# A change to a kernel

A Trainium2 kernel in raw Bass. Each change is traced through the code before it is run; then its result is given, and at the end why.

## The inputs

The reference program's inputs, by name, type and shape:

~~~text
x: float32 [32, 32, 512]
ctx_1024: float32 [32, 257, 512]
mask_1x1xSxS2_ik0: int32 [1, 1, 32, 257]
L0_xattn_Wq: float32 [512, 512]
L0_xattn_bq: float32 [512]
L0_xattn_Wk: float32 [512, 512]
L0_xattn_bk: float32 [512]
L0_xattn_Wv: float32 [512, 512]
L0_xattn_bv: float32 [512]
L0_xattn_Wo: float32 [512, 512]
L0_xattn_bo: float32 [512]
L0_attn_Wq: float32 [512, 512]
L0_attn_bq: float32 [512]
L0_attn_Wk: float32 [512, 512]
L0_attn_bk: float32 [512]
L0_attn_Wv: float32 [512, 512]
L0_attn_bv: float32 [512]
L0_ffn_W1: float32 [8, 512, 2048]
L0_ffn_W2: float32 [8, 2048, 512]
L0_ffn_Wg: float32 [512, 8]
L0_ffn_bg: float32 [8]
~~~

## The kernel

This version passes the check below. Parts that the changes do not touch are left out, as marked.

~~~python
from contextlib import ExitStack
from itertools import count
import concourse.bass as bass
from concourse import mybir
F32 = mybir.dt.float32
F16 = mybir.dt.float16
I32 = mybir.dt.int32
U32 = mybir.dt.uint32
ALU = mybir.AluOpType
ACT = mybir.ActivationFunctionType
AX_X = mybir.AxisListType.X
P = 128
B, S, D = 32, 32, 512
# ... lines 14 to 16 left out
KC = D // P
HC = P // DK
T = B * S
NT = T // P
# ... lines 21 to 24 left out
HALF_SUM_STEPS = {2: 0, 5: 1, 8: 2}
LAST_ROWS = 4 * PB * (D // P)
LM = 256
# ... lines 28 to 33 stand in the diff
CAPS = (160, 160, 160, 160, 136, 112, 136, 120)
STATIC = 2
RANK_AT = (0, 1, 2, 3, 4, 7, 5, 6)
PARTS = [2 if cap > P else 1 for cap in CAPS]
LEAN = PARTS.count(1)
ROUNDS = 1 - (min(CAPS) - T) // CAP
PIECES = 8
NF = D // 2
HT = NT // 2
EPS = 1e-5
SX = 2.0 ** 8
SW = 2.0 ** 12
# ... lines 46 to 49 left out
SF = 2.0 ** 8
SG = 2.0 ** 6
# ... lines 52 to 55 left out
def perceiver_block(nc, i, out):
    ctx = ExitStack()
    with ctx:
# ... lines 59 to 62 left out
        banks = [ctx.enter_context(nc.psum_tensor(f"bank{n}", [P, 512], F32)) for n in range(8)]
        BA, BB, BC, BD, BE, BF, BG, BH = banks
        PROJ_BANKS = (BA, BB, BE)
        SCORE_BANKS = (BC, BD, BF, BH)
# ... lines 67 to 92 left out
            def take(self, shape, dt, parts=P):
                v = view(self.at, shape, dt, parts)
                self.at += -(-size(shape, dt) // 32) * 32
                assert self.at <= self.end, (self.at, self.end)
                return v
        keep = Region(0, 28 * KB)
        x_tok = keep.take([NT, D], F32)
# ... lines 100 to 106 left out
        var_eps = keep.take([NT], F32)
        minus_half = keep.take([NT], F32)
        shift = keep.take([NT], F32)
        rstd = keep.take([NT], F32)
        score_sums = keep.take([PAIRS], F32)
        sums_scaled = keep.take([PAIRS], F32)
        recip = keep.take([PAIRS], F32)
        bk_scaled = keep.take([KC], F32)
# ... lines 115 to 121 stand in the diff
        slot_iota = keep.take([CAP], F32)
        tri16 = keep.take([P], F16)
        ones16 = keep.take([P], F16)
        wg_stage = keep.take([KC, E], F32)
        wg_hl = [keep.take([KC, E], F16) for _ in range(2)]
        bg_bc = keep.take([E], F32)
# ... lines 128 to 132 left out
        logits, is_max, score, slot_of = (keep.take([NT, E], F32) for _ in range(4))
# ... lines 134 to 139 left out
        counts, expert_rank, sorted_counts, order_f = (keep.take([E], F32) for _ in range(4))
        order = keep.take([E], I32)
        place, pair_table = (keep.take([E, E], F32) for _ in range(2))
        ids_table = keep.take([E, 2, E], F32)
        ids_sum = keep.take([E, 2], F32)
        ids_by_expert = [keep.take([E, 2], F32), keep.take([E, 2], F32, parts=CB), keep.take([E, 2], F32)]
        token_cap = keep.take([NT], F32)
        more_rounds = keep.take([1], I32)
# ... lines 148 to 156 stand in the diff
        wk_off = xa.at
        wk = [xa.take([KC, D], F16) for _ in range(2)]
        wv = [xa.take([KC, D], F16) for _ in range(2)]
        wo_off = xa.at
        wo = [xa.take([KC, D], F16) for _ in range(2)]
        attT = [xa.take([KC, T], F16) for _ in range(2)]
        lnT = attT
        stage_off = xa.at
        ctx_stage = [xa.take([KC, PB * LM], F32) for _ in range(2)]
# ... lines 166 to 220 left out
        spec = [[fa.take([KC, D], F32) for _ in range(2)] for _ in range(3)]
# ... lines 222 to 248 left out
        l2_f = xhat1
        l2_hl = [[view(wk_off + (half * 2 + n) * 4 * KB, [HT, D], F16) for n in range(2)] for half in range(2)]
        def l2_tile(n, t):
            return l2_hl[t // HT][n][:, t % HT]
# ... lines 253 to 262 left out
        vlast_stored vl_landed last_zero last_f32 last_f16 p_last_ready pt_landed0 pt_landed1
        fill_ready first_hi first_lo bv_hi bv_lo bk_done ln_var ln_rstd ln_out tr_ps tr_hi tr_free w_hi w_lo bq_done q_ps q_f32 q_hi q_lo ctxl_split last_ps last_hi last_lo
        x_biased proj_ps proj_hi proj_free split_hi split_lo s_ps s_free exp_done
# ... lines 266 to 272 stand in the diff
        def proj_bank(n):
            return PROJ_BANKS[n % 3]
        pv_rows = BG[:].rearrange("p (c b h q) -> p c b h q", b=PB, c=KC, h=2)
# ... lines 276 to 282 left out
        def ln1T_tile(n, t):
            return ln1T[t // HT][n][:, :, t % HT * P:(t % HT + 1) * P]
# ... lines 285 to 288 left out
        def _(sp):
# ... lines 290 to 293 left out
            sp.dma_start(x_tok[:, 0:2], i["x_t"][:, 0:2]).then_inc(s["x_landed0"], 16)
            sp.dma_start(x_tok[:, 2:HT], i["x_t"][:, 2:HT]).then_inc(s["x_landed1"], 16)
# ... lines 296 to 303 left out
            sp.dma_start(x_tok[:, HT:NT], i["x_t"][:, HT:NT]).then_inc(s["x_landed2"], 16)
            sp.dma_start(ctxl_stage, i["ctx_last"]).then_inc(s["ctxl_landed"], 16)
            sp.dma_start(ab_stage, i["ab"]).then_inc(s["ab_landed"], 16)
# ... lines 307 to 335 left out
            for m in range(STEPS):
# ... lines 337 to 339 left out
                if m == 1:
# ... lines 341 to 343 left out
                    for src, dst in ((i["slot_iota"], slot_iota), (i["tri16"], tri16), (i["ones16"], ones16),
# ... lines 345 to 348 left out
                        sp.dma_start(dst, src).then_inc(s["gate_landed"], 16)
# ... lines 350 to 368 left out
            for k in range(PIECES - 1):
                sp.wait_ge(s["e_lo"], from_zero(k - 3))
# ... lines 371 to 383 stand in the diff
                if k == 4:
                    sp.wait_ge(s["l2_stored"], 64)
                    sp.wait_ge(s["xs_done"], 2)
                load_piece(1, 1, k)
            def expert_pieces(n, at):
                e = sp.value_load(order[0:1, bass.ds(at, 1)], min_val=0, max_val=E - 1)
                for k in range(PIECES):
                    sp.wait_ge(s["e_lo"], n * PIECES + (k - 7))
                    load_piece(n, e, k)
            sp.wait_ge(s["routed"], 1)
# ... lines 394 to 402 left out
        def _(pool):
            g = nc.gpsimd
            def power(n):
                ts = slice(LN_GROUPS[n][0], LN_GROUPS[n][-1] + 1)
                pool.wait_ge(s["ln_var"], n + 1)
                g.tensor_tensor(rstd[:, ts], var_eps[:, ts], minus_half[:, ts], ALU.pow).then_inc(s["ln_rstd"], 1)
# ... lines 409 to 424 left out
            def last_keys(m, b):
# ... lines 426 to 428 left out
                g.tensor_tensor(p_last_f[:, js], sm[:, js, LM], recip[:, js], ALU.mult).then_inc(s["last_f32"], 1)
# ... lines 430 to 511 left out
            def l2_lo(t):
                pool.wait_ge(s["l2_hi"], t + 1)
                g.tensor_tensor(l2_tile(1, t), l2_f[:, t, :], l2_tile(0, t), ALU.subtract).then_inc(s["l2_lo"], 1)
            for n in range(2, 5):
                power(n)
            pool.wait_ge(s["unbound"], 4)
            for t in LN_GROUPS[4]:
# ... lines 519 to 526 stand in the diff
            def scatter(n, e):
                for part in range(parts_of(n)):
                    if part == 0 and parts_of(n) == 2:
# ... lines 530 to 538 left out
            def gather_tokens(n, e):
                for part in range(parts_of(n)):
                    g.indirect_dma_start(out=x_rows[part], out_offset=None, in_=i["l2_dram"],
                                         in_offset=bass.IndirectOffsetOnAxis(ap=ids[part][:, e, 0:1].bitcast(U32), axis=0)
                                         ).then_inc(s["x_rows_landed"], 16)
            def expert(n, e):
                if e + 1 < E:
                    if is_first(n - e) and e + 1 == STATIC:
                        pool.wait_ge(s["ids_sorted"], 9)
                        pool.sem_inc(s["pool_waits"], 1)
                    pool.wait_ge(s["xt_ps"], n)
# ... lines 550 to 553 left out
                else:
                    pool.wait_ge(s["x2_stored"], 16)
# ... lines 556 to 559 left out
            def round_(r, first=False):
                if first:
                    pool.wait_ge(s["ids_done"], 1)
                else:
                    pool.wait_ge(s["ids_sorted"], r * 9 + 9)
# ... lines 565 to 570 left out
            pool.wait_ge(s["l2_stored"], 64)
            round_(0, True)
            pool.wait_ge(s["routed"], 1)
# ... lines 574 to 579 left out
        def _(act):
            a = nc.scalar
            def hi(dst, src, scale):
                return a.activation(dst, src, ACT.Copy, scale=scale)
# ... lines 584 to 602 left out
            def query(n):
# ... lines 604 to 606 left out
                a.activation(q_f[n % 2], Q_BANKS[n][:], ACT.Identity, bias=bq_scaled[:, c:c + 1],
                             scale=1.0 / SW).then_inc(s["q_f32"], 1)
            def exp(m, b):
                act.wait_ge(s["s_free"], m * PAIRS + KC + b * KC)
                for j in range(b * KC, b * KC + KC):
                    a.activation(sm[:, j, :], sm[:, j, :], ACT.Exp, bias=neg_max[:, j:j + 1],
                                 scale=-1.0, accum_out=score_sums[:, j:j + 1]
# ... lines 614 to 679 left out
            def step(st, par, landed, cur=True, nxt=True, mixing=None):
# ... lines 681 to 689 left out
                def v_hi(t):
                    if cur:
                        act.wait_ge(s["proj_ps"], n0 + 5 + t)
                        hi(v_hl[0][:, t, :], proj_bank(KC + t)[:], SX / SK).then_inc(s["proj_hi"], 1)
                    else:
                        fold_hi(8 + t)
                def attention_hi():
                    act.wait_ge(s["pv_ps"], st * 2)
                    hi(att_st[0], pv_rows, 1.0 / SP_).then_inc(s["pv_hi"], 1)
# ... lines 699 to 704 left out
                if nxt:
                    act.wait_ge(s[f"ctx_landed{1 - par}"], landed)
                    hi(ctx_hl[1 - par][0], ctx_stage[1 - par], SC).then_inc(s["split_hi"], 1)
# ... lines 708 to 711 left out
                if st - 2 in OUT_STEPS:
                    n = OUT_STEPS.index(st - 2)
                    act.wait_ge(s[f"wo_landed{n}"], 16)
                    hi(wo[0][:, 2 * n:2 * n + 2], wo_stage, SW).then_inc(s["w_hi"], 1)
# ... lines 716 to 730 left out
                    attention_hi()
            for st in range(1, STEPS - 1):
                step(st, st % 2, (st + 1) // 2 * 16 + 16 * (st % 2 == 0), mixing=mixing_of(st))
# ... lines 734 to 740 stand in the diff
                hi(w_hl[k][0], e_stage[at], SG if k < 4 else S2).then_inc(s["e_hi"], 1)
# ... lines 742 to 751 stand in the diff
                a.activation(l2T[:, t].rearrange("p h c x -> p (h c x)"), (BG, BH)[t % 2][:].bitcast(F16), ACT.Copy
                             ).then_inc(s["lt_done"], 1)
            for n, (m, c, half) in enumerate(SPEC_ORDER):
                if n == 6:
                    tokens_hi(ln1T_tile, NT, 1)
                act.wait_ge(s["spec_ps"], n + 1)
                a.activation(spec[m][half][:, c, :], (BC, BD)[n % 2][:], ACT.Identity,
                             bias=dft_bias[:, c, m:m + 1], scale=1.0 / (SX * SF)).then_inc(s["spec_done"], 1)
                if n in EARLY_PIECES:
                    piece_hi(0, EARLY_PIECES.index(n))
                if n == 18:
                    act.wait_ge(s["gate_landed"], 16 * 10)
                    hi(wg_hl[0], wg_stage, SG).then_inc(s["wg_split"], 1)
# ... lines 765 to 787 stand in the diff
                    act.wait_ge(s["h_ps"], n * 8 + k + 1)
                    act.wait_ge(s["h_lo"], from_zero(n * 8 + k - 3))
                    a.activation(hid_f[k % 4][:, :, slots],
                                 H_BANKS[k % 4][:, 0:2 * CAP].rearrange("p (c x) -> p c x", c=2)[:, :, slots],
                                 ACT.Gelu_apprx_tanh, scale=1.0 / (SX * SG)).then_inc(s["gelu_done"], 1)
                    act.wait_ge(s["gelu_done"], n * 8 + k + 1)
                    hi(hid_hl[0][:, 2 * k:2 * k + 2, slots], hid_f[k % 4][:, :, slots], SH).then_inc(s["h_hi"], 1)
# ... lines 795 to 817 left out
            act.wait_ge(s["routed"], 1)
# ... lines 819 to 825 left out
        def _(dve):
            v = nc.vector
            chain = count(1)
            def lo(dst, src, scale, h):
                return v.scalar_tensor_tensor(dst, src, scale, h, ALU.mult, ALU.subtract)
            def variances(ts, scale=1.0):
                for t in ts:
                    last = v.bn_aggr(mean_var[:, t, :], stats[:, t, :])
                last.then_inc(s["chain_dve"], 1)
                dve.wait_ge(s["chain_dve"], next(chain))
                v.tensor_scalar(var_eps[:, ts[0]:ts[-1] + 1], mean_var[:, ts[0]:ts[-1] + 1, 1], EPS, scale, ALU.add,
                                ALU.mult).then_inc(s["ln_var"], 1)
            def normalise(n, dst):
                dve.wait_ge(s["ln_rstd"], n + 1)
                for t in LN_GROUPS[n]:
                    v.tensor_scalar(dst[:, t, :], x_tok[:, t, :], mean_var[:, t, 0:1], rstd[:, t:t + 1],
                                    ALU.subtract, ALU.mult).then_inc(s["ln_out"], 1)
# ... lines 843 to 871 left out
            def scores(st, j):
                bank = SCORE_BANKS[j % 4]
# ... lines 874 to 980 left out
            def step(st, par, cur=True, nxt=True, mixing=None):
# ... lines 982 to 1012 left out
                if st - 2 in OUT_STEPS:
                    n = OUT_STEPS.index(st - 2)
                    dve.wait_ge(s["w_hi"], 3 + n)
                    lo(wo[1][:, 2 * n:2 * n + 2], wo_stage, SW, wo[0][:, 2 * n:2 * n + 2]).then_inc(s["w_lo"], 1)
# ... lines 1017 to 1045 left out
            def x1(t):
                dve.wait_ge(s["wo_ps"], t + 1)
                v.scalar_tensor_tensor(x_tok[:, t, :], (BE, BF, BA, BB)[t % 4][:], 1.0 / (SX * SW), x_tok[:, t, :],
                                       ALU.mult, ALU.add).then_inc(s["x1_done"], 1)
# ... lines 1050 to 1054 left out
            last.then_inc(s["chain_dve"], 1)
            dve.wait_ge(s["chain_dve"], next(chain))
            variances(LN_GROUPS[2])
            x1(HT)
            normalise(2, xhat1)
            x1(HT + 1)
            x1(HT + 2)
            tokens_lo(ln1T_tile, NT, range(HT))
            last = x1(HT + 3)
            last.then_inc(s["chain_dve"], 1)
# ... lines 1065 to 1070 stand in the diff
            rr, ii, ri, ir = (bind_sums[:, n] for n in range(4))
            a1, a2, b2 = (lhs_bind[:, n] for n in range(3))
            def bind(half, parity):
                bs = slice(half * (B // 2), (half + 1) * (B // 2))
                k_, v_ = (spec[m][half][:, 2 * parity:2 * parity + 2] for m in (1, 2))
                by_batch = prod.rearrange("p r (b q) -> p r b q", q=S)
                done = BIND_PRODUCTS[half][parity]
                dve.wait_ge(s["spec_done"], BIND_SPECTRA[half][parity])
                v.tensor_tensor(prod, k_, v_, ALU.mult).then_inc(s["products"], 1)
                dve.wait_ge(s["products"], done + 1)
                v.reduce_sum(bind_sums[:, 0:2, parity, bs], by_batch, AX_X).then_inc(s["products"], 1)
                dve.wait_ge(s["products"], done + 2)
                v.tensor_tensor(prod[:, 0], k_[:, 0], v_[:, 1], ALU.mult)
                v.tensor_tensor(prod[:, 1], k_[:, 1], v_[:, 0], ALU.mult).then_inc(s["products"], 1)
                dve.wait_ge(s["products"], done + 3)
                v.reduce_sum(bind_sums[:, 2:4, parity, bs], by_batch, AX_X).then_inc(s["products"], 1)
# ... lines 1087 to 1091 left out
                if parity == 0:
                    last.then_inc(s["chain_dve"], 1)
                    dve.wait_ge(s["chain_dve"], next(chain))
# ... lines 1095 to 1098 left out
                last.then_inc(s["chain_dve"], 1)
                dve.wait_ge(s["chain_dve"], next(chain))
            def unbind(half, parity):
# ... lines 1102 to 1107 left out
                dve.wait_ge(s["spec_done"], UNBIND_SPECTRA[half][parity])
# ... lines 1109 to 1112 left out
                for r in range(2):
                    dve.wait_ge(s["products"], UNBIND_PRODUCTS[half][parity] + 1 + r)
                    last = v.tensor_tensor(part(1, r), part(1, r), prod[:, r].rearrange("p (b q) -> p b q", q=S), ALU.add)
                last.then_inc(s["unbound"], 1)
                dve.wait_ge(s["unbound"], n + 1)
            def halves(t):
                return x_tok[:, t, :].rearrange("p (h n) -> p h n", h=2)
            def add_even(t):
                even = (BA, BB, BE, BF)[t % 4][:, 0:NF]
                return v.tensor_tensor(halves(t), halves(t), even.unsqueeze(1).broadcast_to((P, 2, NF)), ALU.add)
            def x2(t):
                both, odd = halves(t), (BA, BB, BE, BF)[t % 4][:, NF:D]
                dve.wait_ge(s["irfft_ps"], t + 1)
                if t not in EARLY_EVENS:
                    add_even(t).then_inc(s["chain_dve"], 1)
                    dve.wait_ge(s["chain_dve"], next(chain))
                v.tensor_tensor(both[:, 0], both[:, 0], odd, ALU.add)
# ... lines 1130 to 1138 stand in the diff
            unbind(0, 0)
            piece_lo(0, 1)
            bind(0, 1)
            unbind(0, 1)
            piece_lo(0, 2)
# ... lines 1144 to 1146 left out
            last.then_inc(s["chain_dve"], 1)
            dve.wait_ge(s["chain_dve"], next(chain))
            variances(LN_GROUPS[4], SX ** -2)
            dve.wait_ge(s["wg_split"], 1)
            lo(wg_hl[1], wg_stage, SG, wg_hl[0]).then_inc(s["wg_split"], 1)
            normalise(4, l2_f)
            bind(1, 1)
            unbind(1, 0)
            unbind(1, 1)
# ... lines 1156 to 1164 stand in the diff
                if n == 6:
# ... lines 1166 to 1188 stand in the diff
            v.tensor_tensor(is_max, logits, by_expert(top), ALU.is_equal).then_inc(s["chain_dve"], 1)
            dve.wait_ge(s["chain_dve"], next(chain))
            v.tensor_tensor(score, is_max, by_tile(rank_order), ALU.mult).then_inc(s["chain_dve"], 1)
            dve.wait_ge(s["chain_dve"], next(chain))
            v.reduce_max(top2, score, AX_X).then_inc(s["chain_dve"], 1)
            dve.wait_ge(s["chain_dve"], next(chain))
            v.tensor_tensor(onehot16, score, by_expert(top2), ALU.is_equal).then_inc(s["onehot_done"], 1)
            dve.wait_ge(s["onehot_done"], 1)
            v.tensor_tensor(own_ids, onehot16.unsqueeze(3).broadcast_to((P, NT, E, 2)),
                            tok_ids.unsqueeze(2).broadcast_to((P, NT, E, 2)), ALU.mult).then_inc(s["own_done"], 1)
            dve.wait_ge(s["rank_ps"], 1)
            v.scalar_tensor_tensor(slot_of, BD[:, 0:NT * E].rearrange("p (t e) -> p t e", e=E), 1.0, onehot16,
                                   ALU.add, ALU.mult).then_inc(s["chain_dve"], 1)
            dve.wait_ge(s["chain_dve"], next(chain))
            v.reduce_max(own_rank, slot_of, AX_X).then_inc(s["chain_dve"], 1)
            dve.wait_ge(s["chain_dve"], next(chain))
            def slots(rank):
                for half in range(2):
                    ts = slice(half * HT, (half + 1) * HT)
# ... lines 1208 to 1215 left out
            def gathered(n):
                slots = slice(0, caps_of(n))
                dve.wait_ge(s["xt_ps"], n)
# ... lines 1219 to 1226 left out
            def chained(op):
                op.then_inc(s["chain_dve"], 1)
                dve.wait_ge(s["chain_dve"], next(chain))
# ... lines 1230 to 1241 left out
                v.tensor_scalar(more_rounds, most, 0.0, None, ALU.is_gt).then_inc(s["routed"], 1)
            def sort_ids(r):
                at = STATIC if is_first(r) else 0
                dve.wait_ge(s["ids_taken"], r + 1)
                for n, (table, of) in enumerate(zip((ids[0], ids[1], quarter_ids), ids_by_expert)):
                    parts = CB if n == 1 else P
                    pairs = (parts, E - at, 2, E)
                    v.tensor_tensor(ids_table[0:parts, at:],
                                    of.rearrange("p e n -> p n e").unsqueeze(1).broadcast_to(pairs),
                                    place[0:parts, at:].unsqueeze(2).broadcast_to(pairs), ALU.mult
                                    ).then_inc(s["ids_sorted"], 1)
                    dve.wait_ge(s["ids_sorted"], r * 9 + (3 * n + 1))
                    v.reduce_sum(ids_sum[0:parts, at:], ids_table[0:parts, at:], AX_X).then_inc(s["ids_sorted"], 1)
                    dve.wait_ge(s["ids_sorted"], r * 9 + (3 * n + 2))
                    v.tensor_copy(table[:, at:], ids_sum[0:parts, at:]).then_inc(s["ids_sorted"], 1)
                    if n < 2:
                        dve.wait_ge(s["ids_sorted"], r * 9 + (3 * n + 3))
            def take_ids(r):
                dve.wait_ge(s["ids_ps"], r + 1)
# ... lines 1261 to 1271 left out
                numbers(ids_by_expert, E).then_inc(s["ids_taken"], 1)
# ... lines 1273 to 1285 left out
            def expert(n, prev=True, nxt=True, first=False):
                slots = slice(0, caps_of(n))
                if prev:
                    rows_out(n - 1)
                for k in range(FC // 2):
                    dve.wait_ge(s["h_hi"], n * 8 + k + 1)
                    v.scalar_tensor_tensor(hid_hl[1][:, 2 * k:2 * k + 2, slots], hid_f[k % 4][:, :, slots], SH,
                                           hid_hl[0][:, 2 * k:2 * k + 2, slots], ALU.mult, ALU.subtract
# ... lines 1294 to 1311 stand in the diff
                    for k in range(4, PIECES - 2):
                        piece_lo(n + 1, k)
            def round_(r, first):
                if first:
                    slots(slot_of[:, :, 0])
# ... lines 1317 to 1327 stand in the diff
                    sort_ids(r)
                    for k in range(PIECES - 2):
                        piece_lo(r * E, k)
                    gathered(r * E)
                expert(r * E, prev=False, first=first)
                if first:
# ... lines 1334 to 1341 left out
            dve.wait_ge(s["routed"], 1)
            with dve.If(dve.value_load(more_rounds[0:1, 0:1], min_val=0, max_val=1) > 0):
# ... lines 1344 to 1348 left out
                with dve.Fori(1, ROUNDS) as r:
                    v.tensor_scalar(own_rank, own_rank, -float(CAP), None, ALU.add).then_inc(s["ranks_moved"], 1)
# ... lines 1351 to 1354 left out
        def _(pe):
            m = nc.tensor
            def product(out_ap, pairs):
                pairs = list(pairs)
                for n, (w, x) in enumerate(pairs):
                    last = m.matmul(out_ap, w, x, start=(n == 0), stop=(n == len(pairs) - 1))
                return last
            def split_product(out_ap, w, x, wi, xi):
                return product(out_ap, [(u[wi(c)], z[xi(c)]) for c in range(KC) for u, z in hl_passes(w, x)])
            def transpose_tokens(base, src, half):
                for t in range(half * HT, (half + 1) * HT):
                    pe.wait_ge(s["ln_out"], base + t + 1)
# ... lines 1367 to 1544 left out
            step(STEPS, cur=False)
            def bias_spectra():
                pe.wait_ge(s["ab_split"], 3)
# ... lines 1548 to 1554 stand in the diff
            for t in range(NT):
                pe.wait_ge(s["att_copied"], (2 * t + 2) * (2 * HC))
                pe.wait_ge(s["x1_done"], from_zero(t - 3))
# ... lines 1558 to 1560 left out
                split_product((BE, BF, BA, BB)[t % 4][:], attT, wo,
                              lambda k: (slice(None), k, slice(t * P, (t + 1) * P)),
                              lambda k: (slice(None), k, slice(None))).then_inc(s["wo_ps"], 1)
                if t == NT - 2:
                    pe.wait_ge(s["abias_done"], 1)
# ... lines 1566 to 1569 left out
            def spectra(ns):
                for n in ns:
                    mm, c, half = SPEC_ORDER[n]
                    pe.wait_ge(s["spec_done"], from_zero(n - 1))
                    split_product((BC, BD)[n % 2][:], wf[mm], ln1T[half],
                                  lambda k: (slice(None), k, slice(c * P, (c + 1) * P)),
                                  lambda k: (slice(None), k, slice(None))).then_inc(s["spec_ps"], 1)
            def back(t, parity):
                pe.wait_ge(s["x2_done"], from_zero(t - 3))
                pe.wait_ge(s["unbound"], 2 * (t // HT) + parity + 1)
# ... lines 1580 to 1582 left out
            def gate_transpose(t):
                pe.wait_ge(s["l2_lo"], t + 1)
                pe.wait_ge(s["lt_done"], from_zero(t - 1))
                bank = (BG, BH)[t % 2][:].bitcast(F16)
                for n in range(2):
                    for c in range(KC):
                        slot = n * KC + c
                        last = m.transpose(bank[:, slot * P:(slot + 1) * P], l2_tile(n, t)[:, c * P:(c + 1) * P], ident16)
                last.then_inc(s["lt_ps"], 1)
            def gate(t):
                pe.wait_ge(s["lt_done"], t + 1)
                return product(BC[:, t * E:(t + 1) * E],
                               [(l2T[:, t, u, c, :], wg_hl[z][:, c, :]) for c in range(KC)
                                for u, z in ((0, 0), (0, 1), (1, 0))])
# ... lines 1597 to 1601 left out
            pe.wait_ge(s["idft_landed"], 16)
            for t in range(HT):
                for parity in range(2):
# ... lines 1605 to 1635 stand in the diff
                last = m.matmul(BD[:, (k + 1) * E:NT * E].rearrange("p (t e) -> p t e", e=E), ones16,
                                onehot16[:, k:k + 1, :].broadcast_to((P, NT - 1 - k, E)), start=False, stop=(k == NT - 2))
# ... lines 1638 to 1644 stand in the diff
                                        perm[:, t, :], start=(t == 0), stop=(t == NT - 1))
# ... lines 1646 to 1653 stand in the diff
                pe.wait_ge(s["own_done"], 1)
                pe.wait_ge(s["perm_done"], 2 * r + 4)
                product(BH[:, 0:2 * E], [(perm[:, t, 0:P], own_ids[:, t].rearrange("p e n -> p (e n)"))
                                         for t in range(NT)])
                for j in range(KC):
                    last = product(BH[j * CB:(j + 1) * CB, 2 * E:4 * E],
                                   [(perm[:, t, P:CAP], own_ids[:, t].rearrange("p e n -> p (e n)")) for t in range(NT)])
                last.then_inc(s["ids_ps"], 1)
            def token_transposes(n):
                pe.wait_ge(s["x_rows_landed"], rows_before(n + 1) - 16 * PARTS[0])
                for part, (lo_, hi_) in enumerate(((0, P), (P, CAP))[:parts_of(n)]):
                    for z in range(2):
                        bank = (BG, BH)[z][:].bitcast(F16)
# ... lines 1667 to 1670 left out
                last.then_inc(s["xt_ps"], 1)
# ... lines 1672 to 1742 left out
WAIT_FILLERS = (4, 5)
OUT_STEPS = (10, 12)
FILLERS = 11
LN_GROUPS = [range(HT), range(HT, NT)] * 2 + [range(HT), range(HT, HT + 2), range(HT + 2, NT)]
def host_constants():
# ... lines 1748 to 1758 left out
    hi = fs.astype(np.float16)
    dft16 = np.stack([hi, (fs - hi).astype(np.float16)])
    def chunks(a):
        return np.ascontiguousarray(a.reshape(KC, P, -1).swapaxes(0, 1))
    e, g = np.arange(P)[:, None], np.arange(h)[None, :]
    even, odd = 2 * np.pi * ((2 * e * np.arange(h + 1)) % D) / D, 2 * np.pi * ((e * (2 * g + 1)) % D) / D
    half = np.stack([np.concatenate([np.cos(even), -np.sin(even[:, 1:h])], 1),
                     np.concatenate([np.cos(odd), -np.sin(odd)], 1)], 1)
# ... lines 1767 to 1791 left out
def lay_out(x, ctx_1024, mask_1x1xSxS2_ik0, L0_xattn_Wq, L0_xattn_bq, L0_xattn_Wk, L0_xattn_bk, L0_xattn_Wv,
# ... lines 1793 to 1796 left out
    def chunks(w):
        return np.ascontiguousarray(a(w).reshape(KC, P, -1).swapaxes(0, 1))
# ... lines 1799 to 1806 left out
    last = c[:, LM].reshape(B, KC, P).transpose(2, 1, 0)
    zero = np.zeros_like(a(L0_attn_bq))
    return {
        "x_t": np.ascontiguousarray(a(x).reshape(NT, P, D).swapaxes(0, 1)),
        "ctx_t": np.ascontiguousarray(main), "ctx_last": np.ascontiguousarray(last),
        "mask": np.ascontiguousarray(a(mask_1x1xSxS2_ik0).reshape(S, L)),
        "wq_t": chunks(a(L0_xattn_Wq).T), "wk_t": chunks(a(L0_xattn_Wk).T), "wv_t": chunks(a(L0_xattn_Wv).T),
        "wo_t": chunks(a(L0_xattn_Wo).T),
        "bq": column(L0_xattn_bq), "bk": column(L0_xattn_bk), "bv": a(L0_xattn_bv).reshape(1, KC, P), "bo": a(L0_xattn_bo),
        "awt": np.stack([mirrored(a(w).T) for w in (L0_attn_Wq, L0_attn_Wk, L0_attn_Wv)]),
# ... lines 1817 to 1823 stand in the diff
    import concourse.bacc as bacc
    from concourse.bass_utils import run_bass_kernel_spmd
# ... lines 1826 to 1830 left out
    i["l2_dram"] = nc.dram_tensor("l2_dram", (T, 2 * D), F16, kind="Internal").ap()
    i["x2_dram"] = nc.dram_tensor("x2_dram", (T, D), F32, kind="Internal").ap()
# ... lines 1833 to 1836 left out
~~~

## The check

Each version is built for the chip and then run in the instruction-level simulator with its race detector on. The run must end, and the outputs must be finite and agree with the reference within bounds. A version can fail by a data race, a semaphore race, a deadlock, NaN or inf, wrong values, a read of memory that it has not written, or a refusal by the build. The simulator fills memory that was never written with NaN and refuses most reads of bytes that still belong to an earlier tile.

## Change 1, to the kernel above

~~~diff
--- before.py
+++ after.py
@@ -28,6 +28,7 @@
 PAIRS = PB * KC
 P_BLOCKS = 2 * KC * LM // P + 1
 E, FF = 8, 2048
+AB = 4 + E
 FC = FF // P
 CAP = 160
 CB = CAP - P
@@ -115,7 +116,9 @@
         neg_max = keep.take([PAIRS], F32)
         diag = keep.take([PAIRS], F32, parts=LAST_ROWS)
         own_head = keep.take([2], F32)
-        dft_bias = keep.take([KC, 4], F32)
+        dft_bias = keep.take([KC, AB], F32)
+        gate_spectra = dft_bias[:, :, 4:AB]
+        std1 = keep.take([HT], F32)
         lhs_bind = keep.take([3, 2, B], F32)
         bind_sums = keep.take([4, 2, B], F32)
         perm = keep.take([NT, CAP], F16)
@@ -148,9 +151,9 @@
         ids = [keep.take([E, 2], I32), keep.take([E, 2], I32, parts=CB)]
         quarter_ids = keep.take([E, 2], I32)
         quarter_offset = keep.take([2], F32)
-        ab_stage = keep.take([2, 2, 4], F32)
-        ab_sd = keep.take([2, 2, 4], F32)
-        ab = [keep.take([2, 2, 4], F16) for _ in range(2)]
+        ab_stage, ab_sd = (z.rearrange("p t e -> p (t e)")[:, 0:4 * AB].rearrange("p (a k m) -> p a k m", a=2, k=2)
+                           for z in (is_max, score))
+        ab = [keep.take([2, 2, AB], F16) for _ in range(2)]
         xa = Region(28 * KB, 204 * KB)
         q_off = xa.at
         qT = [xa.take([KC, T], F16) for _ in range(2)]
@@ -266,7 +269,7 @@
         sums_sc recip_done p_hi p_lo q_ready vl_ready pe_waits pv_ps pv_hi pv_free att_copied
         wo_ps x1_done fold_ps fold_hi fold_free wt_sums wt_halves wt_rows ab_split abias_ps abias_done wt_hi wt_lo spec_ps spec_done
         products unbound even_ps even_added irfft_ps x2_done chain_dve chain_pool pool_waits
-        gate_landed l2_shift l2_normal x2_stored l2_stored x_rows_landed own_done xt_ps ids_taken ids_sorted ids_ps wg_split l2_hi l2_lo lt_ps lt_done logits_ps onehot_done rank_ps count_ps routed
+        gate_landed l2_shift l2_normal x2_stored l2_stored x_rows_landed own_done xt_ps ids_taken ids_sorted ids_ps wg_split gate_spectra_ready gate_tokens_ps l2_hi l2_lo lt_ps lt_done logits_ps onehot_done rank_ps count_ps routed
         e_landed0 e_landed1 e_landed2 e_landed3 e_landed4 e_landed5 e_landed6 e_landed7 e_hi e_lo perm_done first_ps xs_done h_ps gelu_done h_hi h_lo
         y_ps y_main y_head y_out ids_done rows_landed scattered ranks_moved""".split()
         s = {n: sem(n) for n in names}
@@ -371,13 +374,14 @@
                 load_piece(0, 0, k)
             l2_rows = i["l2_dram"].rearrange("(h t p) (n d) -> h n p t d", h=2, p=P, n=2)
             for half in range(2):
+                if half:
+                    sp.wait_ge(s["x2_done"], NT)
+                    sp.dma_start(i["x2_dram"].rearrange("(t p) d -> p t d", p=P), x_tok).then_inc(s["x2_stored"], 16)
                 sp.wait_ge(s["l2_lo"], half * HT + HT)
                 for n in range(2):
                     sp.dma_start(l2_rows[half, n], l2_hl[half][n]).then_inc(s["l2_stored"], 16)
             sp.wait_ge(s["e_lo"], PIECES - 4)
             load_piece(0, 0, PIECES - 1)
-            sp.wait_ge(s["x2_done"], NT)
-            sp.dma_start(i["x2_dram"].rearrange("(t p) d -> p t d", p=P), x_tok).then_inc(s["x2_stored"], 16)
             for k in range(PIECES):
                 if k < 4:
                     sp.wait_ge(s["e_lo"], k + 5)
@@ -519,8 +523,8 @@
                 l2_lo(t)
             power(5)
             power(6)
-            l2_lo(LN_GROUPS[5][0])
-            l2_lo(LN_GROUPS[5][1])
+            for t in range(HT, NT):
+                l2_lo(t)
             out_rows = (out.rearrange("b q d -> (b q) d"), out.rearrange("b q (j d) -> (b q j) d", d=P))
             x2_dram_rows = (i["x2_dram"], i["x2_dram"].rearrange("t (j d) -> (t j) d", d=P))
             row_ids, row_counts = (ids[0], quarter_ids), (T, T * KC)
@@ -734,7 +738,7 @@
             step(STEPS - 1, 1, 0, nxt=False)
             step(STEPS, 0, 0, cur=False, nxt=False)
             act.wait_ge(s["abias_ps"], 1)
-            hi(dft_bias, BG[:, 0:KC * 4].rearrange("p (c m) -> p c m", c=KC), 1.0 / (SW * SW)).then_inc(s["abias_done"], 1)
+            hi(dft_bias, BG[:, 0:KC * AB].rearrange("p (c m) -> p c m", c=KC), 1.0 / (SW * SW)).then_inc(s["abias_done"], 1)
             def piece_hi(n, k):
                 at = piece_stage(n, k)
                 act.wait_ge(s[f"e_landed{at}"], piece_landed(n, k))
@@ -742,10 +746,10 @@
             tokens_hi(ln1T_tile, NT, 0)
             act.wait_ge(s["abias_done"], 1)
             def l2_split(t):
-                if t in LN_GROUPS[5]:
+                if t < HT:
+                    act.wait_ge(s["ln_out"], 2 * NT + t + 1)
+                else:
                     act.wait_ge(s["l2_normal"], t - HT + 1)
-                else:
-                    act.wait_ge(s["ln_out"], 2 * NT + (t + 1 if t < HT else t - 1))
                 hi(l2_tile(0, t), l2_f[:, t, :], 1.0).then_inc(s["l2_hi"], 1)
             def gate_transpose_out(t):
                 act.wait_ge(s["lt_ps"], t + 1)
@@ -765,23 +769,18 @@
                 if n == 20:
                     for t in range(HT):
                         l2_split(t)
+            for k in range(4, PIECES - 2):
+                piece_hi(0, k)
             act.wait_ge(s["unbound"], 2)
             for t in range(HT):
                 gate_transpose_out(t)
-            act.wait_ge(s["l2_shift"], 1)
-            for t in LN_GROUPS[5]:
-                a.activation(l2_f[:, t, :], x_tok[:, t, :], ACT.Identity, bias=shift[:, t:t + 1],
-                             scale=rstd[:, t:t + 1]).then_inc(s["l2_normal"], 1)
-                l2_split(t)
-            act.wait_ge(s["unbound"], 4)
-            gate_transpose_out(HT)
-            l2_split(HT + 2)
-            gate_transpose_out(HT + 1)
-            l2_split(HT + 3)
-            gate_transpose_out(HT + 2)
-            gate_transpose_out(HT + 3)
-            for k in range(4, PIECES - 2):
-                piece_hi(0, k)
+            act.wait_ge(s["gate_tokens_ps"], 1)
+            for n, ts in enumerate(LN_GROUPS[5:]):
+                act.wait_ge(s["l2_shift"], n + 1)
+                for t in ts:
+                    a.activation(l2_f[:, t, :], x_tok[:, t, :], ACT.Identity, bias=shift[:, t:t + 1],
+                                 scale=rstd[:, t:t + 1]).then_inc(s["l2_normal"], 1)
+                    l2_split(t)
             def expert(n, prev=True, nxt=True):
                 slots = slice(0, caps_of(n))
                 for k in range(FC // 2):
@@ -1065,6 +1064,12 @@
             dve.wait_ge(s["chain_dve"], next(chain))
             variances(LN_GROUPS[3])
             normalise(3, xhat1)
+            v.scalar_tensor_tensor(std1, var_eps[:, HT:NT], 1.0 / (SX * SG), rstd[:, HT:NT], ALU.mult, ALU.mult)
+            dve.wait_ge(s["abias_done"], 1)
+            v.memset(gate_spectra[0:1, 0], 0.0)
+            v.tensor_scalar(gate_spectra[0:1, 1], gate_spectra[0:1, 1], 0.5, None, ALU.mult
+                            ).then_inc(s["gate_spectra_ready"], 1)
+            dve.wait_ge(s["gate_spectra_ready"], 1)
             def piece_lo(n, k):
                 dve.wait_ge(s["e_hi"], n * 8 + k + 1)
                 lo(w_hl[k][1], e_stage[piece_stage(n, k)], SG if k < 4 else S2, w_hl[k][0]).then_inc(s["e_lo"], 1)
@@ -1130,9 +1135,6 @@
                 v.tensor_tensor(both[:, 1], both[:, 1], odd, ALU.subtract).then_inc(s["x2_done"], 1)
                 dve.wait_ge(s["x2_done"], t + 1)
                 return v.bn_stats(stats[:, t, :], x_tok[:, t, :])
-            def l2_lo(t):
-                dve.wait_ge(s["l2_hi"], t + 1)
-                v.tensor_tensor(l2_tile(1, t), l2_f[:, t, :], l2_tile(0, t), ALU.subtract).then_inc(s["l2_lo"], 1)
             piece_lo(0, 0)
             bind(0, 0)
             tokens_lo(ln1T_tile, NT, range(HT, NT))
@@ -1156,9 +1158,9 @@
             for n, t in enumerate(EARLY_EVENS):
                 dve.wait_ge(s["even_ps"], t - HT + 1)
                 add_even(t).then_inc(s["even_added"], 1)
-            def first_shift():
-                dve.wait_ge(s["ln_rstd"], 6)
-                ts = slice(LN_GROUPS[5][0], LN_GROUPS[5][-1] + 1)
+            def shift_of(n):
+                dve.wait_ge(s["ln_rstd"], n + 1)
+                ts = slice(LN_GROUPS[n][0], LN_GROUPS[n][-1] + 1)
                 v.scalar_tensor_tensor(shift[:, ts], mean_var[:, ts, 0], -1.0, rstd[:, ts],
                                        ALU.mult, ALU.mult).then_inc(s["l2_shift"], 1)
             for n, (t, u) in ((5, LN_GROUPS[5]), (6, LN_GROUPS[6])):
@@ -1166,23 +1168,33 @@
                     dve.wait_ge(s["even_added"], len(EARLY_EVENS))
                 x2(t)
                 if n == 6:
-                    first_shift()
+                    shift_of(5)
                 x2(u).then_inc(s["chain_dve"], 1)
                 dve.wait_ge(s["chain_dve"], next(chain))
                 variances((t, u), SX ** -2)
-            normalise(6, l2_f)
-            dve.wait_ge(s["l2_lo"], HT + 2)
-            for t in LN_GROUPS[6]:
-                l2_lo(t)
-            piece_lo(0, 3)
             def by_tile(z):
                 return z.unsqueeze(1).broadcast_to((P, NT, E))
             def by_expert(z):
                 return z.unsqueeze(2).broadcast_to((P, NT, E))
+            def half_by_expert(z):
+                return z.unsqueeze(2).broadcast_to((P, HT, E))
+            halves_ps = BC[:, 0:4 * HT * E].rearrange("p (n t e) -> p n t e", n=4, e=E)
+            late = logits[:, HT:NT]
             dve.wait_ge(s["logits_ps"], 1)
-            v.scalar_tensor_tensor(
-                logits, BC[:, 0:NT * E].rearrange("p (t e) -> p t e", e=E), 1.0 / (SX * SG), by_tile(bg_bc),
-                ALU.mult, ALU.add).then_inc(s["chain_dve"], 1)
+            v.scalar_tensor_tensor(logits[:, 0:HT], halves_ps[:, 0], 1.0 / (SX * SG),
+                                   bg_bc.unsqueeze(1).broadcast_to((P, HT, E)), ALU.mult, ALU.add)
+            v.tensor_tensor(late, halves_ps[:, 2], half_by_expert(std1), ALU.mult).then_inc(s["chain_dve"], 1)
+            dve.wait_ge(s["chain_dve"], next(chain))
+            for n in (1, 3):
+                v.scalar_tensor_tensor(late, halves_ps[:, n], 2.0 / D, late, ALU.mult, ALU.add
+                                       ).then_inc(s["chain_dve"], 1)
+                dve.wait_ge(s["chain_dve"], next(chain))
+            dve.wait_ge(s["ln_rstd"], 7)
+            v.scalar_tensor_tensor(late, late, 1.0 / SX, half_by_expert(rstd[:, HT:NT]), ALU.mult, ALU.mult
+                                   ).then_inc(s["chain_dve"], 1)
+            shift_of(6)
+            dve.wait_ge(s["chain_dve"], next(chain))
+            v.tensor_tensor(late, late, bg_bc.unsqueeze(1).broadcast_to((P, HT, E)), ALU.add).then_inc(s["chain_dve"], 1)
             dve.wait_ge(s["chain_dve"], next(chain))
             v.reduce_max(top, logits, AX_X).then_inc(s["chain_dve"], 1)
             dve.wait_ge(s["chain_dve"], next(chain))
@@ -1294,18 +1306,21 @@
                                            ).then_inc(s["h_lo"], 1)
                     if first and k == 2:
                         take_ids(0)
-                    if first and k == 4:
+                    if first and k == 5:
                         expert_order()
-                    if first and k == 6:
+                    if first and k == 7:
                         sort_ids(0)
-                    if k == 0:
+                    if first:
+                        if k in (0, 2, 4):
+                            piece_lo(0, 5 + k // 2)
+                    elif k == 0:
                         piece_lo(n, PIECES - 2)
                     elif k == 2:
                         piece_lo(n, PIECES - 1)
                     elif nxt and k == 3:
                         piece_lo(n + 1, 0)
                 if nxt:
-                    for k in range(1, 4):
+                    for k in range(0 if first else 1, 4):
                         piece_lo(n + 1, k)
                 if nxt:
                     gathered(n + 1)
@@ -1317,11 +1332,11 @@
                     dve.wait_ge(s["count_ps"], 1)
                     v.tensor_copy(counts, BE[:, 0:E]).then_inc(s["chain_dve"], 1)
                     dve.wait_ge(s["chain_dve"], next(chain))
-                    piece_lo(0, 4)
+                    piece_lo(0, 3)
                     for c in range(KC):
                         first_gathered(c)
                     slots(own_rank)
-                    piece_lo(0, 5)
+                    piece_lo(0, 4)
                 else:
                     slots(own_rank)
                     take_ids(r)
@@ -1548,7 +1563,7 @@
                 pe.wait_ge(s["pv_free"], STEPS * PB)
                 for c in range(KC):
                     parity, part = divmod(c, 2)
-                    last = product(BG[:, c * 4:(c + 1) * 4],
+                    last = product(BG[:, c * AB:(c + 1) * AB],
                                    [(z[:, parity, k, part * P:(part + 1) * P], u[:, parity, k, :]) for k in range(2)
                                     for u, z in hl_passes(ab, dft)])
                 last.then_inc(s["abias_ps"], 1)
@@ -1605,31 +1620,47 @@
                     last = back(t, parity)
                 last.then_inc(s["irfft_ps"], 1)
             spectra(range(16, 24))
+            def gate_tokens(t):
+                at = (NT + t - HT) * E
+                return product(BC[:, at:at + E],
+                               [(ln1T_tile(u, t)[:, c, :], wg_hl[z][:, c, :]) for c in range(KC)
+                                for u, z in ((0, 0), (0, 1), (1, 0))])
+            def gate_spectrum(t, parity):
+                pe.wait_ge(s["unbound"], 2 + parity + 1)
+                at = (t + 2 * parity * HT) * E
+                return product(BC[:, at:at + E],
+                               [(spec[1][1][:, c, (t - HT) * P:(t - HT + 1) * P], gate_spectra[:, c, :])
+                                for c in (2 * parity, 2 * parity + 1)])
             for t in range(HT, NT):
                 back(t, 0).then_inc(s["even_ps"], 1)
+            pe.wait_ge(s["gate_spectra_ready"], 1)
+            pe.wait_ge(s["spec_done"], 24)
+            for t in range(HT, HT + 2):
+                gate_spectrum(t, 0)
             for t in range(HT, NT):
                 if t in EARLY_EVENS:
                     pe.wait_ge(s["even_added"], EARLY_EVENS.index(t) + 1)
                 back(t, 1).then_inc(s["irfft_ps"], 1)
+                if t in (HT + 1, HT + 2):
+                    gate_transpose(t - HT - 1)
+            pe.wait_ge(s["wg_split"], 2)
+            for t in range(HT, NT):
+                last = gate_tokens(t)
+            last.then_inc(s["gate_tokens_ps"], 1)
+            gate_transpose(2)
+            for t in range(HT + 2, NT):
+                gate_spectrum(t, 0)
+            gate_transpose(3)
+            for t in range(HT, NT):
+                gate_spectrum(t, 1)
             for t in range(HT):
-                gate_transpose(t)
-            pe.wait_ge(s["wg_split"], 2)
-            pe.wait_ge(s["spec_done"], 24)
-            for t in range(HT):
-                gate(t)
-            gate_transpose(HT)
-            gate_transpose(HT + 1)
-            gate_transpose(HT + 2)
-            gate(HT)
-            gate_transpose(HT + 3)
-            for t in range(HT + 1, NT):
                 last = gate(t)
             last.then_inc(s["logits_ps"], 1)
-            def keep_clock(times):
+            def keep_clock(bank, times):
                 for _ in range(times):
-                    m.matmul(BF[:].rearrange("p (c x) -> p c x", c=KC), ones16,
+                    m.matmul(bank[:].rearrange("p (c x) -> p c x", c=KC), ones16,
                              ones16.unsqueeze(1).broadcast_to((P, KC, P)), start=True, stop=True)
-            keep_clock(WAIT_FILLERS[0])
+            keep_clock(BD, WAIT_FILLERS[0])
             pe.wait_ge(s["onehot_done"], 1)
             m.matmul(BD[:, 0:NT * E], tri16, onehot16.rearrange("p t e -> p (t e)"), start=True, stop=False)
             for k in range(NT - 1):
@@ -1638,7 +1669,7 @@
             last.then_inc(s["rank_ps"], 1)
             product(BE[:, 0:E], [(ones16, onehot16[:, k, :]) for k in range(NT)]).then_inc(s["count_ps"], 1)
             def first_gather():
-                keep_clock(WAIT_FILLERS[1])
+                keep_clock(BF, WAIT_FILLERS[1])
                 def gather(c, z, ts):
                     for t in ts:
                         last = m.matmul(FIRST_BANKS[c][:, z * CAP:(z + 1) * CAP], l2_tile(z, t)[:, c * P:(c + 1) * P],
@@ -1646,8 +1677,10 @@
                     return last
                 for half in range(2):
                     pe.wait_ge(s["perm_done"], 1 + half)
+                    pe.wait_ge(s["l2_hi"], HT + half * HT)
                     for c in range(KC):
                         gather(c, 0, range(half * HT, (half + 1) * HT))
+                pe.wait_ge(s["l2_lo"], NT)
                 for c in range(KC):
                     gather(c, 1, range(NT)).then_inc(s["first_ps"], 1)
             def slot_ids(r):
@@ -1817,7 +1850,8 @@
         "wg": chunks(L0_ffn_Wg), "bg": a(L0_ffn_bg),
         "w1": np.ascontiguousarray(a(L0_ffn_W1).reshape(E, KC, P, 4, 512).transpose(0, 3, 2, 1, 4)).reshape(E * 4, P, -1),
         "w2": np.ascontiguousarray(a(L0_ffn_W2).reshape(E, KC, KC, P, D).transpose(0, 1, 3, 2, 4)).reshape(E * 4, P, -1),
-        "ab": chunks(np.stack([a(L0_attn_bq), a(L0_attn_bk), a(L0_attn_bv), zero], 1)).reshape(P, 2, 2, 4),
+        "ab": chunks(np.stack([a(L0_attn_bq), a(L0_attn_bk), a(L0_attn_bv), zero,
+                                 *a(L0_ffn_Wg).T], 1)).reshape(P, 2, 2, AB),
     }
 def kernel(**inputs):
     import numpy as np
~~~

### Trace

1. Hunks in order.
 - New constant `AB = 12`.
 - `dft_bias` grows to [KC,12]; `gate_spectra` is its columns 4..11; `std1` is new.
 - `ab_stage`, `ab_sd` become views of `is_max`, `score`; `ab` grows.
 - Two semaphores are added: `gate_spectra_ready`, `gate_tokens_ps`.
 - SP stores x2 before the second l2 half.
 - Pool does `l2_lo` for tiles 4..7.
 - ACT reads 48 columns of BG, moves `piece_hi(0,4..5)` earlier, and normalises tiles 4..7 after `gate_tokens_ps`.
 - `piece_lo` calls shift.
 - PE gets `gate_tokens`, `gate_spectrum` and reordered transposes; the first fillers move to BD; `first_gather` waits on l2.
 - Host `ab` gains Wg columns.

2. Space and views. `dft_bias` +128 B, `std1` +32, `ab` +128, stages −128: net +160 B in `keep`. The total cannot be formed because some takes are left out. `is_max` has 64 floats and the view takes 4*12 = 48, split (2,2,12). Both parents are taken before the view lines.

3. Do the aliased bytes collide? The stage is written by DMA and consumed into `ab_sd`, `ab`, then `pe.wait_ge(s["ab_split"], 3)`, `abias_ps`, `abias_done`. DVE waits `abias_done` 1 before spectra work, and writes `is_max` much later. The exact split lines are left out, but the chain through `abias_done` orders their output. Closed on that chain.

4. Bias product: `BG[:, c*12:(c+1)*12]`, c = 0..3, columns 0..47, and ACT reads `0:KC * AB` = 48. Host: `chunks` of [512,12] gives [P,4,12], reshaped (P,2,2,12). Sizes agree. ACT's bias columns m = 0..2 are not the bytes DVE edits (4..11), so no overlap.

5. `gate_spectra` edits: `memset` on partition 0, chunk 0, then a halving on partition 0, chunk 1. The increment sits on the second; DVE is strict FIFO, so the memset precedes it. PE waits `gate_spectra_ready` before its first read. In `host_constants` the even columns are 129 cosines then 127 sines if h = 128, so chunk 0 row 0 is DC and chunk 1 row 0 is Nyquist. Parseval with factor 2/D needs Nyquist at half weight, and zero DC removes the mean of the added term, which the third layer norm subtracts anyway. The odd chunks need no correction. The values are coherent.

6. `std1` = (var+EPS) * 1/(SX*SG) * rstd = std/(SX*SG). `normalise(3)` waited `ln_rstd` 4, so both inputs are ready. Overwrites come from DVE's own `variances` and from Pool's `power(5)` and `power(6)` behind `ln_var` 6 and 7, later DVE increments. DVE's later read of `std1` follows the wait on `gate_spectra_ready`.

7. BC columns, E = 8. `gate(t)`, t = 0..3: 0..31, n = 0. `gate_spectrum(4,0)`: 32; `(7,0)`: 56; n = 1. `gate_tokens(4)`: (8+0)*8 = 64, to 95; n = 2. `gate_spectrum(4,1)`: (4+8)*8 = 96, to 127; n = 3. DVE uses 0 as full logits, 2 with `std1`, 1 and 3 with 2/D. Match. Each product opens and closes before the next opens in BC, so one `start` clearing the bank's bits harms nothing finished. PE waits `spec_done` 24 before the first write, so ACT has left BC and BD.

8. Late logits on DVE. `rstd` for tiles 4..7 carries SX because `variances` used SX**-2, and the multiply has 1/SX. Chain: one multiply, two adds, one scale, one bias: five increments, five `next(chain)`. Each operation has one PSUM input. The unincremented `logits[:, 0:HT]` write is before the first chained increment. `shift_of(6)` sits between an increment and its wait and uses `l2_shift`, so counts hold.

9. Does PE cycle? `gate_transpose(0)` comes after back(5,1): needs `l2_lo` 1, from Pool after `unbound` 4 and `l2_hi` 1. ACT gives `l2_hi` 1..4 at n == 20, on `ln_out` 17..20 from `normalise(4)`, which precedes the last unbinds on DVE. None needs back(6,1). `gate_transpose(2)` needs `lt_done` 1; ACT reaches `gate_transpose_out(0)` after pieces 4, 5 and `unbound` 2, ahead of its `gate_tokens_ps` wait. `gate_transpose(3)` needs `lt_done` 2. `gate(3)` needs `lt_done` 4. No cycle.

10. `gate_tokens` reads ln1T tiles 4..7 later than before. Who may overwrite them? ACT's second-half l2 writes are behind `act.wait_ge(s["gate_tokens_ps"], 1)`, on the last product; PE completes in order. The first-half l2 writes at n == 20 touch half 0's l2 only. ln1T's placement is left out.

11. `piece_hi(0, 4)` and `(0, 5)` now precede `unbound` 4. Do `w_hl[4]`, `w_hl[5]` share bytes with `spec`, `prod` or ln1T? Their placement is left out. They follow `spec_ps` 24, so `wf` is free. Nothing printed shows an overlap. This stays an open risk. `l2T` tiles 0..3 are gated by `unbound` 2 and `lt_ps`; the transposes still follow every back of half 0, and half-1 `l2T` is no longer written.

12. Tiles 4..7 on ACT: `l2_shift` 1 follows x2 of 4, 5 and `ln_rstd` 6; `l2_shift` 2 follows `ln_rstd` 7. `l2_normal` t-3 orders the split. Pool's `l2_lo(4)` waits `l2_hi` 5, after `power(6)`, which needs only DVE. `first_gather` waits `l2_hi` 4, 8 and `l2_lo` 8. So the removed DVE waits are replaced.

13. Pieces. SP loads: k = 4 needs `e_lo` 1, 6 needs 3; piece 7 needs 4. DVE order: 0,1,2 early, 3 and 4 in `round_`, 5, 6, 7 at expert trips 0, 2, 4, then (1,0..3). Each once, in order. Second-expert loads k = 0..3 need `e_lo` 5..8; 8 comes after `h_hi` 5. `w_hl[3]` for expert 1 can only be refilled after hidden products 6, 7 of expert 0, so waiting for it there is consistent. W1 piece 3 has lo before the expert starts. Whether PE asks for `e_lo` 6 earlier is left out.

14. SP: x2 store waits `x2_done` 8, set by DVE without SP; then `l2_lo` 8. PE's later DMA consumers still wait `l2_stored` 64. No cycle.

15. Fillers: BD's readers finished by `spec_done` 24. BF fillers come after `onehot_done`, which DVE raises after all x2 reads. No PSUM conflict. The rank product restarts BD with `start=True`.

16. Weighing: no printed line gives a fault. The riskiest new access is the late ln1T read in `gate_tokens`, closed by `act.wait_ge(s["gate_tokens_ps"], 1)`. The remaining doubt is the unseen placement of `w_hl[4..5]` (a data race) and unseen `e_lo` waits on PE (a deadlock). The forecast is a pass.

Verdict before the run: it passes the check (chance of passing: 77 in 100).

### Result

The version passed the check. It also gave the right result on a Trainium2 chip.

## Why change 1 passed

A near version failed with a data race:

~~~text
PsumBankConflict: PSUM bank conflict (core 0): PE WRITE(bank5) and the earlier DVE READ(bank5) both use PSUM bank 5, partitions 0-31, and nothing orders them: the earlier instruction is DVE instruction #874 and engine PE is only synchronized with DVE instructions through #857.
Prior Instruction I-4563 : DVE TensorTensor out=[dt.float32@arena_set+3840:[[52224, 128], [1, 256]]] in=[dt.float32@arena_set+3840:[[52224, 128], [1, 256]], dt.float32@bank5_set+256:[[512, 128], [1, 256]]] op=AluOpType.subtract  update:S[x2_done]++1
[cut]
~~~

From that version to this one:

~~~diff
--- before.py
+++ after.py
@@ -1657,9 +1657,9 @@
                 last = gate(t)
             last.then_inc(s["logits_ps"], 1)
-            def keep_clock(times):
+            def keep_clock(bank, times):
                 for _ in range(times):
-                    m.matmul(BF[:].rearrange("p (c x) -> p c x", c=KC), ones16,
+                    m.matmul(bank[:].rearrange("p (c x) -> p c x", c=KC), ones16,
                              ones16.unsqueeze(1).broadcast_to((P, KC, P)), start=True, stop=True)
-            keep_clock(WAIT_FILLERS[0])
+            keep_clock(BD, WAIT_FILLERS[0])
             pe.wait_ge(s["onehot_done"], 1)
             m.matmul(BD[:, 0:NT * E], tri16, onehot16.rearrange("p t e -> p (t e)"), start=True, stop=False)
@@ -1670,5 +1670,5 @@
             product(BE[:, 0:E], [(ones16, onehot16[:, k, :]) for k in range(NT)]).then_inc(s["count_ps"], 1)
             def first_gather():
-                keep_clock(WAIT_FILLERS[1])
+                keep_clock(BF, WAIT_FILLERS[1])
                 def gather(c, z, ts):
                     for t in ts:
~~~

The easiest break is the first PE filler burst. Before the fillers, the old PE stream ran `gate(t)` for all tiles, each waiting on `lt_done`. For tile 7 that led back through `lt_ps`, `l2_lo` and `normalise(6, l2_f)` to `x2(7)`, so fillers into BF were ordered behind its read. The change takes late logits from `gate_tokens` and `gate_spectrum`, so nothing PE waits on before the fillers covers `x2(7)`.

`keep_clock(BD, WAIT_FILLERS[0])` keeps this right: BD's last spectra reader is ACT, and PE has already passed `pe.wait_ge(s["spec_done"], 24)`. `keep_clock(BF, WAIT_FILLERS[1])` comes after PE's `onehot_done` wait, which DVE raises after its x2 reads.

The near version kept BF in both bursts. Its message names a DVE `subtract` reading `bank5_set+256` and updating `x2_done`: the odd half of BF in `x2`. The output offset 3840 is 7 * 512 + 256 and `x_tok` is the first take of `keep`, so t = 7. PE was synchronised only through DVE #857, the read is #874. The printed part of the message does not name the PE writer, but the diff changes the bank of the first burst alone and the race is gone, so it is that burst.

The deciding rule comes from the message and the Trainium skill's PSUM page: two engines on one bank and quadrant need an ordering, whatever the addresses.

The trace in hindsight. The forecast was right. Step 15 decided it: BD is free at `spec_done` 24 and BF is reused only after `onehot_done`. It did not say why BF stopped being safe for the first burst, and step 16 ranked the ln1T read as riskiest instead.

Step 14 is false: "PE's later DMA consumers still wait `l2_stored` 64". The printed waits for 64 are Pool's, before `round_(0, True)`, and SP's at `k == 4`; no printed PE line has one. Step 8's "Each operation has one PSUM input" should read at most one: the scale by `rstd` and the bias add read no PSUM.

Steps 3, 10, 11 and 13 rested partly on left-out lines; step 13's `w_hl[3]` refill claim was a guess. The pass settles, for the simulator, the doubts about `w_hl[4..5]` placement and PE's unseen `e_lo` waits. The chip run gave a right result.

To carry over. When a change removes a PE dependency that led back to a DVE result, recheck each later PE write, clock fillers included, for a PSUM bank whose last DVE read was ordered only through that dependency.
